# A change to a kernel

A Trainium2 kernel in Tile. Each change is traced through the code before it is run; then its result is given, and at the end why.

## The inputs

From the reference program:

~~~python
kernel_name = 'mk_adaln_d1_jaxref_r4_0a29e5'
_drawn_inputs = setup_inputs
def setup_inputs(seed: int=0):
    np.random.seed(seed)
    _w = jnp.asarray
    def _L0_attn_setup():
        import jax, jax.numpy as jnp
        import numpy as np
        B, C, L = (64, 128, 1024)
        key = jax.random.key(seed)
        x = jax.random.normal(key, (B, C, L), dtype=jnp.float32)
        return {'x': x}
    _L0_attn_in = _L0_attn_setup()
    def _L0_ffn_setup():
        import jax, jax.numpy as jnp
        import numpy as np
        D_MODEL = 1024
        D_FF = 2752
        key = jax.random.key(seed)
        k1, k2, k3, k4 = jax.random.split(key, 4)
        x = jax.random.normal(k1, (2, 512, D_MODEL), dtype=jnp.float32)
        W_gate = jax.random.normal(k2, (D_FF, D_MODEL), dtype=jnp.float32) * D_MODEL ** (-0.5)
        W_up = jax.random.normal(k3, (D_FF, D_MODEL), dtype=jnp.float32) * D_MODEL ** (-0.5)
        W_down = jax.random.normal(k4, (D_MODEL, D_FF), dtype=jnp.float32) * D_FF ** (-0.5)
        return {'x': x, 'W_gate': W_gate, 'W_up': W_up, 'W_down': W_down}
    _L0_ffn_in = _L0_ffn_setup()
    _L0_c = _w((lambda *s: np.random.randn(*s).astype(np.float32) * 0.05)(2, 1024))
    _L0_wmod = _w((lambda *s: np.random.randn(*s).astype(np.float32) * 0.05)(1024, 6 * 1024) * 1024 ** (-0.5))
    _d = {'L0_attn_x': _L0_attn_in['x'], 'L0_ffn_W_gate': _L0_ffn_in['W_gate'], 'L0_ffn_W_up': _L0_ffn_in['W_up'], 'L0_ffn_W_down': _L0_ffn_in['W_down'], 'L0_c': _L0_c, 'L0_wmod': _L0_wmod}
    _x0 = _d['L0_attn_x']
    _d['L0_attn_x'] = jax.random.normal(jax.random.fold_in(jax.random.key(seed), 1), (2, 2048, 1024), dtype=_x0.dtype)
    del _x0
    return _d
def setup_inputs(seed=0):
    import zlib
    import numpy as np
    out = dict(_drawn_inputs(seed))
    spreads = {}
    factors = {}
    for name, (base, spread) in spreads.items():
        noise = np.random.default_rng([zlib.crc32(name.encode()), seed]).standard_normal(out[name].shape)
        drawn = base * np.exp(spread * noise) if base else spread * noise
        out[name] = jnp.asarray(drawn.astype(out[name].dtype))
    for name, factor in factors.items():
        out[name] = (out[name] * factor).astype(out[name].dtype)
    return out
~~~

## The kernel

This version passes the check below. Parts that the changes do not touch are left out, as marked.

~~~python
from contextlib import ExitStack
import concourse.bass as bass
import concourse.tile as tile
from concourse import bass_isa, mybir
from concourse._compat import with_exitstack
from concourse.masks import make_identity
F32 = mybir.dt.float32
F16 = mybir.dt.float16
I32 = mybir.dt.int32
AF = mybir.ActivationFunctionType
ALU = mybir.AluOpType
AX = mybir.AxisListType
PSUM = bass.MemoryType.PSUM
DRAM = bass.MemoryType.DRAM
P = 128
D = 1024
KB = D // P
NTOK = 2048
NCH = NTOK // P
FF = 2752
NF = FF // P
FT = FF - NF * P
NP = NF // 2
KD = 20
KH = KD // 2
TU = 256
NU = NTOK // TU
# ... lines 28 to 30 left out
GU_STEPS = (("X", 1), ("Y", 6), ("Z", 5), ("X", 2), ("Y", 7), ("Z", 3), ("Y", 4))
DN_STEPS = (("X", 1), ("Z", 5), ("Y", 6), ("X", 2), ("Y", 7), ("Z", 3), ("Y", 4))
PARTS = ((0, 0), (0, 1), (1, 0))
@with_exitstack
def adaln_kernel(ctx, tc, x, xT, wgp, wg20, wgl, wd, wd20, wd21, wmod, cT, out, nunits=NU):
    nc = tc.nc
    V, S, G, T, Q = nc.vector, nc.scalar, nc.gpsimd, nc.tensor, nc.sync
    const = ctx.enter_context(tc.tile_pool(name="const", bufs=1))
    small = ctx.enter_context(tc.tile_pool(name="small", bufs=2))
    tmp = ctx.enter_context(tc.tile_pool(name="tmp", bufs=2))
    evp = ctx.enter_context(tc.tile_pool(name="evp", bufs=2))
    wp = ctx.enter_context(tc.tile_pool(name="wp", bufs=5))
    dr = ctx.enter_context(tc.tile_pool(name="dr", bufs=1, space=DRAM))
    ps = ctx.enter_context(tc.tile_pool(name="ps", bufs=2, space=PSUM))
    def ct(shape, name, dt=F32):
        return const.tile(shape, dt, tag=name, name=name)
    big = ct([P, 3, KB * 2 * TU], "big")
    hbt = ct([P, 8 * 4 * TU], "hbt")
# ... lines 49 to 56 stand in the diff
    zt = big[:, 2].rearrange("p (k n c) -> p k n c", k=KB, n=2)
    flat = lambda t: t.rearrange("p a b -> p (a b)")
    def xtile(u):
        return big[:, u % 2].rearrange("p (k n c) -> p k n c", k=KB, n=2)
    ident = ct([P, P], "ident")
    make_identity(nc, ident)
    ones = ct([P, P], "ones")
    V.memset(ones, 1.0 / D)
    epst = ct([P, 1], "epst")
    V.memset(epst, EPS)
    def pow2_tail(pe, s, inv):
        r = small.tile([P, 1], F32, tag="p2r", name="p2r")
        V.reciprocal(r, pe)
        V.tensor_single_scalar(s, r, KSC, ALU.mult)
        V.tensor_single_scalar(inv, pe, 1.0 / KSC, ALU.mult)
    def pow2_from_sumsq(col, s, inv):
        a = small.tile([P, 1], F32, tag="p2a", name="p2a")
        G.partition_all_reduce(a, col, P, bass_isa.ReduceOp.max)
        b = small.tile([P, 1], F32, tag="p2b", name="p2b")
        V.tensor_single_scalar(b, a, 1e-30, ALU.max)
        c = small.tile([P, 1], I32, tag="p2c", name="p2c")
        V.tensor_scalar(c, b.bitcast(I32), 1, 0x7F800000, ALU.logical_shift_right, ALU.bitwise_and)
        d = small.tile([P, 1], I32, tag="p2d", name="p2d")
        V.tensor_single_scalar(d, c, 0x20000000, ALU.add)
        pow2_tail(d.bitcast(F32), s, inv)
    def sumsq(src, col):
        n = src.shape[-1] * (src.shape[-2] if src.ndim > 2 else 1)
        j = evp.tile([P, D], BF16, tag="junk", name="junk", bufs=1)
        p = src.shape[0]
        jv = j[0:p, 0:n]
        if src.ndim > 2:
            jv = jv.rearrange("p (a b) -> p a b", a=src.shape[1])
        S.activation(jv, src, AF.Square, accum_out=col)
    def rsqrt(dst, v, shape, pool, tag):
        s = pool.tile(shape, F32, tag=tag, name=tag + "s")
        S.activation(s, v, AF.Sqrt, bias=epst)
        n = shape[-1]
        for o in range(0, n, P):
            V.reciprocal(dst[:, o:min(n, o + P)], s[:, o:min(n, o + P)])
        V.scalar_tensor_tensor(s, v, EPS, dst, ALU.add, ALU.mult)
# ... lines 97 to 104 stand in the diff
    S.activation(csT, csT, AF.Silu)
    nwm = [0]
    def mod_section(j):
        pm = [ps.tile([P, 512], F32, tag="Z", name=f"pm{j}_{h}") for h in range(2)]
        for kk in range(KB // 2):
            o = 4 * (nwm[0] % 5)
            nwm[0] += 1
            wm = H[:, o:o + 4].rearrange("p (k a) n c -> p k (a n c)", k=2)
            Q.dma_start(wm, wmod[2 * kk * P:(2 * kk + 2) * P, j * D:(j + 1) * D].rearrange("(k p) e -> p k e", p=P))
            for i in range(2):
                k = 2 * kk + i
                for h in range(2):
                    T.matmul(pm[h][0:2, :], csT[:, k, :], wm[:, i, h * 512:(h + 1) * 512],
                             start=k == 0, stop=k == KB - 1)
        row = [evp.tile([P, 512], F32, tag="ev", name=f"row{j}_{h}", bufs=3) for h in range(2)]
        for h in range(2):
            S.copy(row[h][0:2], pm[h][0:2, :])
        pt = ps.tile([P, KB, 2], F32, tag="X", name=f"pt{j}")
        for k in range(KB):
            T.transpose(pt[:, k, :], row[k // 4][0:2, (k % 4) * P:(k % 4 + 1) * P], ident[0:2, 0:2])
        m = ct([P, KB, 2], f"mod{j}")
        V.tensor_copy(m, pt)
        return m
    def gate(g):
        sg = small.tile([P, KB, 2], F32, tag="sg", name="sg")
        V.tensor_scalar(sg, g, 0.0, None, ALU.is_ge)
        V.tensor_scalar(sg, sg, 2.0, -1.0, ALU.mult, ALU.add)
        ab = small.tile([P, KB, 2], F32, tag="ab", name="ab")
        V.tensor_scalar(ab.bitcast(I32), g.bitcast(I32), 0x7FFFFFFF, None, ALU.bitwise_and)
        V.tensor_single_scalar(ab, ab, 0.25, ALU.max)
        V.tensor_tensor(g, ab, sg, ALU.mult)
    NG = NCH // 4
    mom0 = ct([P, KB, NG, 6], "mom0")
    s1 = ct([P, KB, NG], "s1")
    z11 = ct([P, KB, NG], "z11")
    z01 = ct([P, KB, NG], "z01")
# ... lines 141 to 143 left out
    mods = {}
    def load_group(g):
        xg = [xnat[2 * (g % 2) + n] for n in range(2)]
        for c in range(0, 4, 2):
            for n in range(2):
                t0 = (4 * g + c) * P
# ... lines 150 to 152 left out
    def stats(g):
        xg = xgs[g]
        tok = small.tile([P, 2, 2, 4], F32, tag="tok", name="tok")
        for c0 in range(0, 4, 2):
# ... lines 157 to 174 left out
            V.tensor_single_scalar(vv[:, 1], sm, 1.0 / D, ALU.mult)
            rg = small.tile([P, 4], F32, tag="rg", name="rg")
            rsqrt(rg, vv.rearrange("p n c -> p (n c)"), [P, 4], small, "rq")
            V.tensor_copy(tok[:, 0, :, cc], rg.rearrange("p (n c) -> p n c", n=2))
            for c in range(c0, c0 + 2):
                for n in range(2):
                    G.tensor_scalar(xg[n][:, c, :], xg[n][:, c, :], tok[:, 1, n, c:c + 1], tok[:, 0, n, c:c + 1],
                                    ALU.add, ALU.mult)
        p16 = ps.tile([P, P], F32, tag="st", name="p16")
        T.transpose(p16[0:16, :], tok.rearrange("p w n c -> p (w n c)"), ident)
        rows = evp.tile([P, 512], F32, tag="ev", name="rows", bufs=3)[0:16, 0:P]
        V.tensor_copy(rows, p16[0:16, :])
        Q.dma_start(stat[g].rearrange("w n (c p) -> (w n c) p", p=P), rows)
    def moments(g):
        xg = xgs[g]
        for k in range(KB):
            pz = [ps.tile([P, 512], F32, tag="XY"[n], name=f"pz{n}") for n in range(2)]
            for n in range(2):
                for c in range(4):
                    T.transpose(pz[n][:, c * P:(c + 1) * P], xg[n][:, c, k * P:(k + 1) * P], ident)
            V.bn_stats(out=mom0[:, k, g, :], in_=pz[0])
            z1 = evp.tile([P, 512], F32, tag="e1", name="z1")
            S.activation(z1, pz[1], AF.Copy, accum_out=s1[:, k, g:g + 1])
# ... lines 198 to 204 stand in the diff
    dgl = dr.tile([P, 2 * KB * P], F16, tag="dgl", name="dgl")
    dwd = {(m, i): dr.tile([P, 2 * KH * P], F16, tag=f"dwd{m}_{i}", name=f"dwd{m}_{i}")
# ... lines 207 to 270 stand in the diff
        Q.dma_start(r1[0:FT], wd21)
# ... lines 272 to 284 stand in the diff
        gb = mod_section(5)
        gate(gb)
        b1 = ct([P, KB, 2], "b1")
        V.tensor_single_scalar(b1, cb, 1.0, ALU.add)
        mx = small.tile([P, 2], F32, tag="mx", name="mx")
        V.tensor_reduce(mx[:, 0:1], b1.rearrange("p k n -> p (k n)"), AX.X, ALU.max, apply_absolute_value=True)
        V.tensor_reduce(mx[:, 1:2], sb.rearrange("p k n -> p (k n)"), AX.X, ALU.max, apply_absolute_value=True)
        V.scalar_tensor_tensor(mx[:, 0:1], mx[:, 0:1], 33.0, mx[:, 1:2], ALU.mult, ALU.add)
        ma = small.tile([P, 1], F32, tag="ma", name="ma")
        G.partition_all_reduce(ma, mx[:, 0:1], P, bass_isa.ReduceOp.max)
        V.tensor_single_scalar(ma, ma, 1e-15, ALU.max)
        pe = small.tile([P, 1], F32, tag="mpe", name="mpe")
        V.tensor_scalar(pe.bitcast(I32), ma.bitcast(I32), 0x7F800000, None, ALU.bitwise_and)
        sh = ct([P, 1], "sh")
        inv_h = ct([P, 1], "inv_h")
        pow2_tail(pe, sh, inv_h)
# ... lines 301 to 308 stand in the diff
        Q.dma_start(bct, stat[u // 2][:, :, u % 2 * TU:(u % 2 + 1) * TU].partition_broadcast(P))
        E = G if u else V
        nb = [bct[:, i].rearrange("p n c -> p (n c)").unsqueeze(1).broadcast_to([P, 2, 2 * TU]) for i in range(2)]
        f3 = lambda t: t.rearrange("p k n c -> p k (n c)")
        zf, xf = f3(z), f3(xt)
        for q in range(0, KB, 2):
            k = slice(q, q + 2)
            V.tensor_tensor(zf[:, k], xf[:, k], nb[1], ALU.add)
            V.tensor_tensor(zf[:, k], zf[:, k], nb[0], ALU.mult)
            yield
        new_acc = lambda: tmp.tile([P, 2 * TU], F32, tag="acc", name="acc", bufs=1)
        def total(acc):
            pm = ps.tile([P, 2 * TU], F32, tag="st", name="pst")
            T.matmul(pm, ones, acc, start=True, stop=True)
            return pm
        acc = new_acc()
# ... lines 325 to 332 stand in the diff
            yield
        pm = total(acc)
        mean = tmp.tile([P, 2 * TU], F32, tag="r2", name="mean")
        S.copy(mean, pm)
        yield
        acc = new_acc()
        for q in range(KB):
            V.tensor_tensor(zf[:, q], xf[:, q], mean, ALU.subtract)
            if q == 0:
                S.activation(acc, zf[:, q], AF.Square)
            else:
                sq = tmp.tile([P, 2 * TU], F32, tag="o", name="sq", bufs=3)
                S.activation(sq, zf[:, q], AF.Square)
                E.tensor_tensor(acc, acc, sq, ALU.add)
            if q % 2:
                yield
        pv = total(acc)
        r2 = tmp.tile([P, 2 * TU], F32, tag="r2", name="r2")
        rsqrt(r2, pv, [P, 2 * TU], tmp, "r2")
        yield
        r2 = r2.rearrange("p (n c) -> p n c", n=2)
        for n in range(2):
            for q in range(KB):
# ... lines 356 to 358 left out
                if q % 2:
                    yield
    def right_gu():
        b11, b12, b21, b22 = (zt[:, 4 * i:4 * i + 4, n] for i in range(2) for n in range(2))
        def op(i, src):
            S.copy(hb[:, i, 0], src)
            V.tensor_tensor(hb[:, i, 1], src, hb[:, i, 0], ALU.subtract)
        op(1, b11)
        V.tensor_tensor(b11, b12, b11, ALU.subtract)
        yield
        op(5, b11)
        V.tensor_tensor(b11, b22, b11, ALU.subtract)
        yield
        op(6, b11)
        op(2, b21)
        yield
        V.tensor_tensor(b21, b21, b11, ALU.subtract)
        op(0, b12)
        V.tensor_tensor(b12, b22, b12, ALU.subtract)
        yield
        op(7, b12)
        op(3, b22)
# ... lines 381 to 389 stand in the diff
        nf = min(2, NF - 2 * p)
        acc = {a: ps.tile([P, 2, TU], F32, tag=a, name=f"p{a}") for a in "XYZ"}
        pt = {a: acc[a][:, 0:nf] for a in "XYZ"}
        inv = inv_f[:, p:p + 1]
        et = lambda tag, **kw: evp.tile([P, 2, TU], F32, tag=tag, name=tag, **kw)[:, 0:nf]
        seen = set()
        for si, (a, i) in enumerate(GU_STEPS):
            w = ws(i).rearrange("p (h f k c) -> p h f k c", h=2, f=nf, k=4)
            for f in range(nf):
                for k in range(4):
                    for j, (wa, ha) in enumerate(PARTS):
                        T.matmul(pt[a][:, f], w[:, wa, f, k], hb[:, i, ha, k], start=a not in seen,
                                 stop=k == 3 and j == 2, skip_group_check=True)
                        seen.add(a)
            if si == 0:
                e1 = et("e1")
                S.copy(e1, pt["X"])
            if si == 1:
                u2 = et("ev", bufs=3)
                V.tensor_tensor(u2, pt["Y"], e1, ALU.add)
            if si == 2:
                e5 = et("e5", bufs=1)
                S.copy(e5, pt["Z"])
            if si == 3:
                sl = et("sil")
                S.activation(sl, pt["X"], AF.Silu, scale=inv)
            if si == 4:
                c22 = et("ev", bufs=3)
                V.tensor_tensor(c22, pt["Y"], e1, ALU.add)
                V.tensor_tensor(c22, c22, e5, ALU.add)
            if si == 5:
                V.tensor_tensor(u2, pt["Z"], u2, ALU.add)
                sr = et("sil")
                S.activation(sr, u2, AF.Silu, scale=inv)
                V.scalar_tensor_tensor(H[:, 2 * p:2 * p + nf, 1], c22, inv, sr, ALU.mult, ALU.mult)
            if si == 6:
                c21 = et("ev", bufs=3)
                V.tensor_tensor(c21, pt["Y"], e1, ALU.add)
# ... lines 428 to 441 stand in the diff
        up = evp.tile([P, 2, TU], F32, tag="ev", name="up", bufs=3)
        S.activation(sl[0:FT], pl[0:FT], AF.Silu, scale=inv[0:FT])
        S.activation(up[0:FT], pl[FT:P], AF.Copy, scale=inv[FT:P])
        V.memset(asq[:, NP + 1:NP + 2], 0.0)
        V.tensor_tensor(H[0:FT, NF], up[0:FT], sl[0:FT], ALU.mult)
        sumsq(H[0:FT, NF].rearrange("p n c -> p (n c)"), asq[0:FT, NP + 1:NP + 2])
    def unit(u, side, nxt):
        xt = xtile(u)
        asq = small.tile([P, NP + 2], F32, tag="asq", name="asq")
        sc = [small.tile([P, 1], F32, tag=f"sA{i}", name=f"sA{i}") for i in range(2)]
        iv = [small.tile([P, 1], F32, tag=f"iA{i}", name=f"iA{i}") for i in range(2)]
        def close_scale(i, lo, hi):
            c = small.tile([P, 1], F32, tag="cm", name="cm")
            V.tensor_reduce(c, asq[:, lo:hi], AX.X, ALU.max)
            pow2_from_sumsq(c, sc[i], iv[i])
        hq = {(i, n): H[:, KH * i:KH * (i + 1), n] for i in range(2) for n in range(2)}
        b11, b12, b21, b22 = hq[0, 0], hq[0, 1], hq[1, 0], hq[1, 1]
        CH = ((0, 4), (4, 7), (7, 10))
        def right_dn(si):
            i = DN_STEPS[si][1]
            dst = rot16[:, si % 2]
            for lo, hi in CH:
                c = lambda t: t[:, lo:hi]
                if i == 5:
                    G.tensor_tensor(c(b11), c(b12), c(b11), ALU.subtract)
                if i == 6:
                    G.tensor_tensor(c(b11), c(b22), c(b11), ALU.subtract)
                if i == 7:
                    G.tensor_tensor(c(b12), c(b22), c(b12), ALU.subtract)
                if i == 4:
# ... lines 472 to 499 stand in the diff
                    w = wtile(n, f"w{p}_{i}")
                    Q.dma_start(w, dgu[p, i])
                    return w
# ... lines 503 to 521 stand in the diff
                V.tensor_scalar(gbw[:, m], mods["gb"][:, m], inv_wd[:, m % 4:m % 4 + 1], None, ALU.mult)
            V.tensor_scalar(gbt, mods["gb"], inv_wd[:, 4:5], None, ALU.mult)
        cA = small.tile([P, KB, 2], F32, tag="cA", name="cA")
        cB = small.tile([P, KB, 2], F32, tag="cB", name="cB")
        V.tensor_scalar(cA, gbw, iv[0], None, ALU.mult)
        V.tensor_scalar(cB, gbt, iv[1], None, ALU.mult)
        acc = {(a, h): ps.tile([P, 2, TU], F32, tag=a, name=f"d{a}{h}") for a in "XYZ" for h in range(2)}
        def add_to(a, h, j, m, n):
            V.scalar_tensor_tensor(xt[:, m, n], acc[a, h][:, j], cA[:, m, n:n + 1], xt[:, m, n], ALU.mult, ALU.add)
        TO = {0: ("12", "21", "22"), 1: ("22",), 2: ("12",), 3: ("11",), 4: ("22",), 5: ("12",), 6: ("21",)}
        seen = set()
        for si, (a, i) in enumerate(DN_STEPS):
            if si + 1 < 7:
                right_dn(si + 1)
            else:
                for f in range(2):
                    n = FT if f else P
                    split(hp[0:n, f, 0], hp[0:n, f, 1], H[0:n, KD + f].rearrange("p n c -> p (n c)"), sc[1][0:n])
            for mm in range(4):
# ... lines 541 to 550 stand in the diff
                for to in TO[si]:
                    for j in range(2):
                        add_to(a, h, j, 2 * h + j + 4 * (to[0] == "2"), int(to[1] == "2"))
            if nxt is not None:
                if si < 4:
                    for _ in range(4):
                        run_gen(side)
                if si == 3:
                    for _ in side:
                        pass
                if si >= 4:
                    run_gen(nxt)
                    run_gen(nxt)
        for m in range(KB):
            pB = ps.tile([P, 2 * TU], F32, tag="XZ"[m % 2], name="pB")
# ... lines 566 to 596 stand in the diff
    stats(0)
    g0 = prep(0)
    stats(1)
    moments(0)
    load_group(2)
    mods[1] = mod_section(1)
    stats(2)
    moments(1)
    load_group(3)
    stats(3)
    moments(2)
    for _ in range(4):
# ... lines 609 to 675 stand in the diff
    A = np.ascontiguousarray
    x = A(L0_attn_x)
    n = NF * P
    gate = np.asarray(L0_ffn_W_gate)
    up = np.asarray(L0_ffn_W_up)
    down = np.asarray(L0_ffn_W_down)
    wm = np.stack([w[:n].reshape(NF, P, 2, 4, P).transpose(0, 4, 2, 3, 1) for w in (gate, up)], axis=2)
    wgp = A(wm[:2 * NP].reshape(NP, 2, P, 4, 4 * P).transpose(0, 2, 3, 1, 4).reshape(NP, P, 4, 8 * P))
    wg20 = A(wm[2 * NP].reshape(P, 4, 4 * P))
    wgl = A(np.concatenate([w[n:].reshape(FT, KB, P).transpose(2, 1, 0) for w in (gate, up)], axis=2).reshape(P, D))
    dT = down.T
    d6 = dT[:KD * P].reshape(2, KH, P, 2, 4, P).transpose(4, 2, 3, 0, 1, 5)
    return dict(
        x=x,
        xT=A(x.reshape(2, NU, TU, KB, P).transpose(1, 4, 3, 0, 2).reshape(NU, P, KB * 2 * TU)),
        wgp=wgp,
        wg20=wg20,
        wgl=wgl,
        wd=A(d6.reshape(4, P, 4, KH * P)),
        wd20=A(dT[KD * P:n].reshape(P, D)),
        wd21=A(dT[n:].reshape(FT, D)),
# ... lines 697 to 715 left out
~~~

## The check

Each version is built for the chip and then run in the instruction-level simulator with its race detector on. The run must end, and the outputs must be finite and agree with the reference within bounds. A version can fail by a data race, a semaphore race, a deadlock, NaN or inf, wrong values, a read of memory that it has not written, or a refusal by the build. The simulator fills memory that was never written with NaN and refuses most reads of bytes that still belong to an earlier tile. Tile gives a tile its slot at its first write; tiles of one tag take their slots in the order in which the code first writes them, while other ready work may be reordered; a deadlock over slots is found when the kernel is built. The race detector takes semaphore waits and drains, with what follows from them, as order. Queue order serves between TensorE's matmuls and transposes, except in the row-tile case below; on another engine it does not order a compute instruction's write after an earlier compute instruction's read, whatever the distance. It also counts as data races, when nothing orders them, two engines on one PSUM bank and 32-partition quadrant, reads included; two matmuls from different row tiles of one tiling mode into one bank and quadrant; and two Pool instructions in which different Q7 cores both read or both write the same 16 partitions, the cores being counted from each operand's start partition. A wait on an engine's compute instruction covers its earlier compute instructions. Most reads of SBUF or PSUM bytes last written under another tensor's name are refused, padding included.

## Change 1, to the kernel above

~~~diff
--- before.py
+++ after.py
@@ -49,8 +49,7 @@
     H = ct([P, NF + 1, 2, TU], "H")
     rot = ct([P, 2 * KH * TU], "rot")
     hp = ct([P, 2, 2, 2 * TU], "hp", F16)
-    wt20 = ct([P, 2, KB, P], "wt20", F16)
-    wt21 = ct([P, 2, KB, P], "wt21", F16)
+    wt = ct([P, 2, 2, KB, P], "wt", F16)
     bct = ct([P, 2, 2, TU], "bct")
     hb = hbt.bitcast(F16).rearrange("p (o h k c) -> p o h k c", o=8, h=2, k=4)
     rot16 = rot.bitcast(F16).rearrange("p (s h k c) -> p s h k c", s=2, h=2, k=KH)
@@ -97,8 +96,11 @@
         V.tensor_tensor(s, s, dst, ALU.mult)
         V.tensor_scalar(s, s, -0.5, 1.5, ALU.mult, ALU.add)
         V.tensor_tensor(dst, dst, s, ALU.mult)
-    def split(dst_hi, dst_lo, src, s):
-        S.activation(dst_hi, src, AF.Copy, scale=s)
+    def split(dst_hi, dst_lo, src, s, on_pool=False):
+        if on_pool:
+            G.tensor_scalar(dst_hi, src, s, 0.0, ALU.mult, ALU.add)
+        else:
+            S.activation(dst_hi, src, AF.Copy, scale=s)
         V.scalar_tensor_tensor(dst_lo, src, s, dst_hi, ALU.mult, ALU.subtract)
     csT = ct([P, KB, 2], "csT")
     Q.dma_start(csT, cT)
@@ -198,7 +200,10 @@
             sumsq(z1, z11[:, k, g:g + 1])
             pr = evp.tile([P, 512], F32, tag="sil", name="pr")
             V.tensor_tensor_reduce(pr, pz[0], z1, 1.0, 0.0, ALU.mult, ALU.add, accum_out=z01[:, k, g:g + 1])
+    s_gu = ct([P, NP + 2], "s_gu")
+    s_wd = ct([P, 1], "s_wd")
     inv_gu = ct([P, NP + 2], "inv_gu")
+    inv_f = ct([P, NP + 2], "inv_f")
     inv_wd = ct([P, 5], "inv_wd")
     dgu = {(p, i): dr.tile([P, 2 * min(2, NF - 2 * p) * 4 * P], F16, tag=f"dgu{p}_{i}", name=f"dgu{p}_{i}")
            for p in range(NP + 1) for i in range(1, 8)}
@@ -207,64 +212,78 @@
            for m in range(4) for i in range(1, 8)}
     def wtile(n, name):
         return wp.tile([P, 2 * KH * P], F16, tag="w", name=name)[:, 0:n]
-    hpf = hp.rearrange("p a b c -> p (a b c)").bitcast(F32)
-    class Left:
-        def __init__(self, q, s2, n, dst, inv, keep):
-            self.q, self.s2, self.n, self.dst, self.inv, self.keep = q, s2, n, dst, inv, keep
-            self.s = small.tile([P, 1], F32, tag="sw" + keep, name="sw")
-            self.w = {}
-        def load(self, src):
-            for i in range(4):
-                Q.dma_start(self.q[i], src[:, i])
-        def scale(self):
-            c = 1 if self.n <= D else 2
-            sq = small.tile([P, 4 * c], F32, tag="sqw" + self.keep, name="sqw")
-            n = self.n // c
-            for i in range(4 * c):
-                sumsq(self.q[i // c][:, i % c * n:(i % c + 1) * n], sq[:, i:i + 1])
-            c = small.tile([P, 1], F32, tag="sqc", name="sqc")
-            V.tensor_reduce(c, sq, AX.X, ALU.max)
-            pow2_from_sumsq(c, self.s, self.inv)
-        def build(self, i):
-            a11, a12, a21, a22 = self.q
-            if i == 6:
-                G.tensor_tensor(a21, a11, a21, ALU.subtract)
-                G.tensor_tensor(self.s2, a22, a21, ALU.subtract)
-            if i == 5:
-                G.tensor_tensor(a11, self.s2, a11, ALU.add)
-            if i == 3:
-                G.tensor_tensor(a12, a12, self.s2, ALU.subtract)
-            src = {1: a11, 2: a12, 3: a12, 4: a22, 5: a11, 6: self.s2, 7: a21}[i]
-            w = wtile(2 * self.n, "w0")
-            split(w[:, 0:self.n], w[:, self.n:], src, self.s)
-            Q.dma_start(self.dst(i), w)
-            return w
-    ORDER = [i for _, i in GU_STEPS]
-    def left_gu(p):
-        n = min(2, NF - 2 * p) * 4 * P
-        base = big[:, 1 + p % 2]
-        q = [base[:, i * D:i * D + n] for i in range(4)]
-        s2 = (hpf if p % 2 == 0 else H[:, 20:22].rearrange("p a b c -> p (a b c)"))[:, 0:n]
-        L = Left(q, s2, n, lambda i: dgu[p, i], inv_gu[:, p:p + 1], "g")
-        return L
     def gu_src(p):
         return wgp[p] if p < NP else wg20
-    def left_wd(m):
+    ORDER = [i for _, i in GU_STEPS]
+    PLAIN = {1: 0, 2: 1, 4: 3}
+    AHEAD0, AHEAD1 = 3, 4
+    def scale_of(sq, s, inv):
+        c = small.tile([P, 1], F32, tag="sqc", name="sqc")
+        V.tensor_reduce(c, sq, AX.X, ALU.max)
+        pow2_from_sumsq(c, s, inv)
+    def combine(q, i):
+        a11, a12, a21, a22 = q
+        if i == 6:
+            G.tensor_tensor(a21, a11, a21, ALU.subtract)
+            G.tensor_tensor(a22, a22, a21, ALU.subtract)
+        if i == 5:
+            G.tensor_tensor(a11, a22, a11, ALU.add)
+        if i == 3:
+            G.tensor_tensor(a12, a12, a22, ALU.subtract)
+        return {3: a12, 5: a11, 6: a22, 7: a21}[i]
+    class Pair:
+        def __init__(self, p, base):
+            self.p, self.n = p, min(2, NF - 2 * p) * 4 * P
+            self.q = [base[:, i * D:i * D + self.n] for i in range(4)]
+            self.s = s_gu[:, p:p + 1]
+            self.sq = small.tile([P, 4], F32, tag="sqp", name="sqp", bufs=3)
+            self.w = {}
+        def load(self):
+            for i in range(4):
+                Q.dma_start(self.q[i], gu_src(self.p)[:, i])
+        def sums(self, i):
+            sumsq(self.q[i], self.sq[:, i:i + 1])
+        def scale(self):
+            scale_of(self.sq, self.s, inv_gu[:, self.p:self.p + 1])
+            V.tensor_scalar(inv_f[:, self.p:self.p + 1], inv_gu[:, self.p:self.p + 1], mods["inv_h"], None, ALU.mult)
+        def block(self, i):
+            w = self.w[i] = wtile(2 * self.n, "wq")
+            split(w[:, 0:self.n], w[:, self.n:], self.q[i], self.s, on_pool=i % 2 == 1)
+            if i != 2:
+                Q.dma_start(dgu[self.p, (1, 2, 0, 4)[i]], w)
+        def operand(self, i):
+            w = self.w[i] = wtile(2 * self.n, "wo")
+            if i in PLAIN:
+                Q.dma_start(w, dgu[self.p, i])
+            else:
+                split(w[:, 0:self.n], w[:, self.n:], combine(self.q, i), self.s)
+                Q.dma_start(dgu[self.p, i], w)
+    def prep_wd():
         n = KH * P
+        h = n // 2
         q = [rot[:, i * n:(i + 1) * n] for i in range(4)]
-        return Left(q, q[3], n, lambda i: dwd[m, i], inv_wd[:, m:m + 1], "d")
-    def prep_left_over():
-        r = big[:, 1 + (NP + 1) % 2, 0:D]
-        Q.dma_start(r, wgl)
-        w = wtile(2 * D, "wl0")
-        sq = small.tile([P, 1], F32, tag="sq1", name="sq1")
-        sumsq(r, sq)
-        s = small.tile([P, 1], F32, tag="swl", name="swl")
-        pow2_from_sumsq(sq, s, inv_gu[:, NP + 1:NP + 2])
-        split(w[:, 0:D], w[:, D:], r, s)
-        Q.dma_start(dgl, w)
-        return w
-    def prep_wd_tail():
+        wf = wt.rearrange("p a b c d -> p (a b c d)")
+        place = [wf[:, i * n:(i + 1) * n] for i in range(3)] + [hp.rearrange("p a b c -> p (a b c)")[:, 0:n]]
+        nh = 0
+        for m in range(4):
+            for i in range(4):
+                Q.dma_start(q[i], wd[m][:, i])
+            yield
+            sq = small.tile([P, 8], F32, tag="sqd", name="sqd")
+            for i in range(4):
+                for g in range(2):
+                    sumsq(q[i][:, g * h:(g + 1) * h], sq[:, 2 * i + g:2 * i + g + 1])
+                if i % 2:
+                    yield
+            scale_of(sq, s_wd, inv_wd[:, m:m + 1])
+            for i in (4, 1, 2, 6, 5, 7, 3):
+                src = q[PLAIN[i]] if i in PLAIN else combine(q, i)
+                for g in range(2):
+                    w = place[nh % 4]
+                    nh += 1
+                    split(w[:, 0:h], w[:, h:n], src[:, g * h:(g + 1) * h], s_wd)
+                    Q.dma_start(dwd[m, i][:, g * n:(g + 1) * n], w)
+                yield
         r, r1 = rot[:, 0:D], rot[:, D:2 * D]
         V.memset(r1, 0.0)
         Q.dma_start(r, wd20)
@@ -272,13 +291,23 @@
         sq = small.tile([P, 2], F32, tag="sqt", name="sqt")
         for i, rr in enumerate((r, r1)):
             sumsq(rr, sq[:, i:i + 1])
-        q = small.tile([P, 1], F32, tag="sq1", name="sq1")
-        V.tensor_tensor(q, sq[:, 0:1], sq[:, 1:2], ALU.max)
-        s = small.tile([P, 1], F32, tag="swl", name="swt")
-        pow2_from_sumsq(q, s, inv_wd[:, 4:5])
-        for rr, ww in ((r, wt20), (r1, wt21)):
-            ww = ww.rearrange("p h m c -> p h (m c)")
-            split(ww[:, 0], ww[:, 1], rr, s)
+        scale_of(sq, s_wd, inv_wd[:, 4:5])
+        for i, rr in enumerate((r, r1)):
+            ww = wt[:, i].rearrange("p h m c -> p h (m c)")
+            split(ww[:, 0], ww[:, 1], rr, s_wd)
+        yield
+    def prep_left_over():
+        r = zt.rearrange("p k n c -> p (k n c)")[:, 0:D]
+        Q.dma_start(r, wgl)
+        w = wtile(2 * D, "wl0")
+        sq = small.tile([P, 1], F32, tag="sq1", name="sq1")
+        sumsq(r, sq)
+        s = small.tile([P, 1], F32, tag="swl", name="swl")
+        pow2_from_sumsq(sq, s, inv_gu[:, NP + 1:NP + 2])
+        V.tensor_scalar(inv_f[:, NP + 1:NP + 2], inv_gu[:, NP + 1:NP + 2], mods["inv_h"], None, ALU.mult)
+        split(w[:, 0:D], w[:, D:], r, s)
+        Q.dma_start(dgl, w)
+        return w
     def mod_b():
         sb = mod_section(3)
         cb = mod_section(4)
@@ -301,8 +330,8 @@
         V.tensor_scalar(b1, b1, sh, None, ALU.mult)
         V.tensor_scalar(sb, sb, sh, None, ALU.mult)
         mods.update(b1=b1, sb=sb, gb=gb, inv_h=inv_h)
-    alpha = ct([P, KB, 2, 2], "alpha")
-    beta = ct([P, KB, 2], "beta")
+    alpha = ct([P, 2, 2, KB], "alpha")
+    beta = ct([P, 2, KB], "beta")
     def prep(u):
         xt, z = xtile(u), zt
         Q.dma_start(xt.rearrange("p k n c -> p (k n c)"), xT[u])
@@ -325,8 +354,8 @@
         for q in range(KB):
             o = tmp.tile([P, 2, TU], F32, tag="o", name="o", bufs=3)
             for n in range(2):
-                S.activation(o[:, n], z[:, q, 0], AF.Identity, scale=alpha[:, q, n, 0:1], bias=beta[:, q, n:n + 1])
-                V.scalar_tensor_tensor(o[:, n], z[:, q, 1], alpha[:, q, n, 1:2], o[:, n], ALU.mult, ALU.add)
+                S.activation(o[:, n], z[:, q, 0], AF.Identity, scale=alpha[:, n, 0, q:q + 1], bias=beta[:, n, q:q + 1])
+                V.scalar_tensor_tensor(o[:, n], z[:, q, 1], alpha[:, n, 1, q:q + 1], o[:, n], ALU.mult, ALU.add)
             E.tensor_tensor(xt[:, q], xt[:, q], o, ALU.add)
             if q:
                 E.tensor_tensor(acc, xf[:, 0] if q == 1 else acc, xf[:, q], ALU.add)
@@ -381,9 +410,38 @@
         yield
         op(4, b21)
         yield
+    hb0 = hbt[:, 0:KB * 2 * TU].bitcast(F16).rearrange("p (h k c) -> p h k c", h=2, k=KB)
+    def right_gu_plain():
+        zf = zt.rearrange("p k n c -> p k (n c)")
+        for k in range(0, KB, 2):
+            kk = slice(k, k + 2)
+            S.copy(hb0[:, 0, kk], zf[:, kk])
+            V.tensor_tensor(hb0[:, 1, kk], zf[:, kk], hb0[:, 0, kk], ALU.subtract)
+    def gu_plain(p, tick, asq):
+        nf = min(2, NF - 2 * p)
+        inv = inv_f[:, p:p + 1]
+        pt = {(m, f): ps.tile([P, 2, TU], F32, tag="XYZ"[(4 * p + 2 * m + f) % 3], name=f"g{m}{f}")
+              for m in range(2) for f in range(nf)}
+        for i in range(4):
+            m, kh = i // 2, i % 2
+            w = pairs[p].w.pop(i).rearrange("p (h f k c) -> p h f k c", h=2, f=nf, k=4)
+            for f in range(nf):
+                for k in range(4):
+                    for j, (wa, ha) in enumerate(PARTS):
+                        T.matmul(pt[m, f].rearrange("p n c -> p (n c)"), w[:, wa, f, k], hb0[:, ha, 4 * kh + k],
+                                 start=kh == 0 and k == 0 and j == 0, stop=kh == 1 and k == 3 and j == 2)
+            if kh:
+                for f in range(nf):
+                    if m == 0:
+                        sil = evp.tile([P, 2, TU], F32, tag="ev", name="silp", bufs=3)
+                        S.activation(sil, pt[m, f], AF.Silu, scale=inv)
+                        pt["s", f] = sil
+                    else:
+                        V.scalar_tensor_tensor(H[:, 2 * p + f], pt[m, f], inv, pt["s", f], ALU.mult, ALU.mult)
+            tick(i)
+        sumsq(H[:, 2 * p:2 * p + nf].rearrange("p f n c -> p (f n c)"), asq[:, p:p + 1])
     def run_gen(g):
         return next(g, 0) != 0
-    inv_f = ct([P, NP + 2], "inv_f")
     gbw = ct([P, KB, 2], "gbw")
     gbt = ct([P, KB, 2], "gbt")
     def gu_pair(u, p, ws, asq, tick):
@@ -428,14 +486,15 @@
                 V.scalar_tensor_tensor(H[:, 2 * p:2 * p + nf, 0], c21, inv, sl, ALU.mult, ALU.mult)
             tick(si)
         sumsq(H[:, 2 * p:2 * p + nf].rearrange("p f n c -> p (f n c)"), asq[:, p:p + 1])
-    def gu_left_over(w, asq):
+    def gu_left_over(u, w, asq):
         pl = ps.tile([P, 2, TU], F32, tag="X", name="pl")
         w = w.rearrange("p (h k c) -> p h k c", h=2, k=KB)
-        for n in range(2):
+        for n in range(2 if u else 1):
             for k in range(KB):
                 o = ((1, 0), (2, 3))[k // 4][n]
                 for j, (wa, ha) in enumerate(PARTS):
-                    T.matmul(pl[:, n], w[:, wa, k], hb[:, o, ha, k % 4], start=n == 0 and k == 0 and j == 0,
+                    T.matmul(pl[:, n] if u else pl.rearrange("p n c -> p (n c)"), w[:, wa, k],
+                             hb[:, o, ha, k % 4] if u else hb0[:, ha, k], start=n == 0 and k == 0 and j == 0,
                              stop=k == KB - 1 and j == 2, skip_group_check=True)
         inv = inv_f[:, NP + 1:NP + 2]
         sl = evp.tile([P, 2, TU], F32, tag="sil", name="sil")
@@ -472,28 +531,36 @@
                     G.tensor_tensor(c(b21), c(b21), c(b11), ALU.subtract)
                 src = c({1: b11, 5: b11, 6: b11, 2: b21, 7: b12, 3: b22, 4: b21}[i])
                 split(dst[:, 0, lo:hi], dst[:, 1, lo:hi], src, sc[0])
-        if u == 0:
-            wd_gen = wd_prep()
-            over = []
+        wd_gen = prep_wd()
+        over = []
         for p in range(NP + 1):
             if u == 0:
-                V.tensor_scalar(inv_f[:, p:p + 1], inv_gu[:, p:p + 1], mods["inv_h"], None, ALU.mult)
-                cur = lefts[p]
-                def ws(i):
-                    return cur.w.pop(i)
-                def tick(si):
-                    if si == 0 and p + 1 <= NP:
-                        lefts[p + 1].scale()
-                    build_next(7 * p + si + 1 + AHEAD)
-                    if si == 7 - 1 - AHEAD and p + 2 <= NP:
-                        lefts[p + 2] = left_gu(p + 2)
-                        lefts[p + 2].load(gu_src(p + 2))
+                def tick(i):
+                    build0(4 * p + i + 1 + AHEAD0)
+                    if p + 2 <= NP and i == 3 - AHEAD0:
+                        pairs[p + 2] = Pair(p + 2, big[:, 1 + p % 2])
+                        pairs[p + 2].load()
+                    if p + 1 <= NP:
+                        if 0 < i < 3:
+                            pairs[p + 1].sums(2 * i - 2)
+                            pairs[p + 1].sums(2 * i - 1)
+                        if i == 2:
+                            pairs[p + 1].scale()
                     run_gen(wd_gen)
                     if p == NP:
-                        if si == 0:
+                        if i == 0:
                             over.append(prep_left_over())
-                        if si >= 7 - 1 - AHEAD:
-                            run_gen(side)
+                        run_gen(side)
+                gu_plain(p, tick, asq)
+            elif u == 1:
+                def tick(si):
+                    build1(7 * p + si + 1 + AHEAD1)
+                    if si == 5 - AHEAD1 and p + 2 <= NP:
+                        pairs[p + 2] = Pair(p + 2, rot if p % 2 == 0 else big[:, 2])
+                        pairs[p + 2].load()
+                    if p >= 9:
+                        run_gen(side)
+                gu_pair(u, p, pairs[p].w.pop, asq, tick)
             else:
                 def ws(i):
                     n = 2 * min(2, NF - 2 * p) * 4 * P
@@ -503,19 +570,18 @@
                 def tick(si):
                     if si % 3 == 0:
                         run_gen(side)
-            gu_pair(u, p, ws, asq, tick)
+                gu_pair(u, p, ws, asq, tick)
             if p == NP - 1:
                 close_scale(0, 0, NP)
         if u == 0:
             for _ in wd_gen:
                 pass
             w = over[0]
-            V.tensor_scalar(inv_f[:, NP + 1:NP + 2], inv_gu[:, NP + 1:NP + 2], mods["inv_h"], None, ALU.mult)
         else:
             w = wtile(2 * D, "wl")
             Q.dma_start(w, dgl)
         right_dn(0)
-        gu_left_over(w, asq)
+        gu_left_over(u, w, asq)
         close_scale(1, NP, NP + 2)
         if u == 0:
             for m in range(KB):
@@ -541,10 +607,10 @@
                 h, j = mm // 2, mm % 2
                 w = wtile(2 * KH * P, f"wd{i}_{mm}")
                 Q.dma_start(w, dwd[mm, i])
-                w = w.rearrange("p (h k c) -> p h k c", h=2, k=KH)
+                w = w.rearrange("p (g h k c) -> p g h k c", g=2, h=2, k=KH // 2)
                 for k in range(KH):
                     for jj, (wa, ha) in enumerate(PARTS):
-                        T.matmul(acc[a, h][:, j], w[:, wa, k], rot16[:, si % 2, ha, k], start=(a, h) not in seen,
+                        T.matmul(acc[a, h][:, j], w[:, k // 5, wa, k % 5], rot16[:, si % 2, ha, k], start=(a, h) not in seen,
                                  stop=k == KH - 1 and jj == 2, skip_group_check=True)
                         seen.add((a, h))
             for h in range(2):
@@ -566,31 +632,19 @@
             for i in range(6):
                 k, (wa, ha) = i // 3, PARTS[i % 3]
                 n = FT if k else P
-                T.matmul(pB, (wt20, wt21)[k][0:n, wa, m, :], hp[0:n, k, ha, :], start=i == 0, stop=i == 5)
+                T.matmul(pB, wt[0:n, k, wa, m, :], hp[0:n, k, ha, :], start=i == 0, stop=i == 5)
             for n in range(2):
                 V.scalar_tensor_tensor(xt[:, m, n], pB[:, n * TU:(n + 1) * TU], cB[:, m, n:n + 1], xt[:, m, n],
                                        ALU.mult, ALU.add)
             if m % 2:
                 Q.dma_start(out[u][:, m - 1:m + 1], xt[:, m - 1:m + 1].rearrange("p m n c -> p m (n c)"))
-    def build_next(g):
-        p, si = g // 7, g % 7
-        if p <= NP:
-            lefts[p].w[ORDER[si]] = lefts[p].build(ORDER[si])
-    def wd_prep():
-        for m in range(4):
-            L = left_wd(m)
-            L.load(wd[m])
-            yield
-            L.scale()
-            yield
-            for i in (4, 1, 2, 6, 5, 7, 3):
-                L.build(i)
-                yield
-                yield
-        prep_wd_tail()
-        yield
-    AHEAD = 3
-    lefts = {0: left_gu(0)}
+    def build0(g):
+        if g // 4 <= NP:
+            pairs[g // 4].block(g % 4)
+    def build1(g):
+        if g // 7 <= NP:
+            pairs[g // 7].operand(ORDER[g % 7])
+    pairs = {0: Pair(0, big[:, 1])}
     mods[0] = mod_section(0)
     load_group(0)
     load_group(1)
@@ -609,67 +663,75 @@
         next(g0)
     moments(3)
     mods[2] = mod_section(2)
-    lefts[0].load(gu_src(0))
-    lefts[0].scale()
+    pairs[0].load()
+    for i in range(4):
+        pairs[0].sums(i)
     sa, ca, ga = mods[0], mods[1], mods[2]
-    S0 = ct([P, KB], "S0")
-    S1 = ct([P, KB], "S1")
-    Z = {(i, j): ct([P, KB], f"Z{i}{j}") for i, j in ((0, 0), (0, 1), (1, 1))}
+    nk = lambda t: t.rearrange("p k n -> p n k")
+    bn = lambda t: nk(t).unsqueeze(2).broadcast_to([P, 2, 2, KB])
+    bm = lambda t: nk(t).unsqueeze(1).broadcast_to([P, 2, 2, KB])
+    four = lambda name: ct([P, 2, 2, KB], name)
+    a1 = ct([P, KB, 2], "a1")
+    V.tensor_single_scalar(a1, ca, 1.0, ALU.add)
+    gate(ga)
+    aa = four("aa")
+    V.tensor_tensor(aa, bn(a1), bm(a1), ALU.mult)
+    hs = ct([P, KB, 2], "hs")
+    V.tensor_single_scalar(hs, sa, NTOK / 2.0, ALU.mult)
+    eye = four("eye")
+    V.memset(eye, 0.0)
+    for n in range(2):
+        V.memset(eye[:, n, n], 1.0)
+    Sz = ct([P, KB, 2], "Sz")
+    Zz = four("Zz")
     mv0 = ct([P, KB, 2], "mv0")
     for k in range(KB):
         V.bn_aggr(out=mv0[:, k, :], in_=mom0[:, k])
-    V.tensor_single_scalar(S0, mv0[:, :, 0], float(NTOK), ALU.mult)
-    V.tensor_tensor(Z[0, 0], mv0[:, :, 0], mv0[:, :, 0], ALU.mult)
-    V.tensor_tensor(Z[0, 0], Z[0, 0], mv0[:, :, 1], ALU.add)
-    V.tensor_single_scalar(Z[0, 0], Z[0, 0], float(NTOK), ALU.mult)
-    V.tensor_reduce(S1, s1, AX.X, ALU.add)
-    V.tensor_reduce(Z[1, 1], z11, AX.X, ALU.add)
-    V.tensor_reduce(Z[0, 1], z01, AX.X, ALU.add)
-    Sn = (S0, S1)
-    a1 = ct([P, KB, 2], "a1")
-    V.tensor_single_scalar(a1, ca, 1.0, ALU.add)
-    gate(ga)
-    Gm = {}
-    t0 = ct([P, KB], "gt0")
-    t1 = ct([P, KB], "gt1")
-    for i, j in ((0, 0), (0, 1), (1, 1)):
-        g = Gm[i, j] = Gm[j, i] = ct([P, KB], f"G{i}{j}")
-        V.tensor_tensor(g, Z[i, j], a1[:, :, i], ALU.mult)
-        V.tensor_tensor(g, g, a1[:, :, j], ALU.mult)
-        for p, q in ((i, j), (j, i)):
-            V.tensor_tensor(t0, Sn[p], a1[:, :, p], ALU.mult)
-            V.tensor_tensor(t0, t0, sa[:, :, q], ALU.mult)
-            V.tensor_tensor(g, g, t0, ALU.add)
-        V.tensor_tensor(t0, sa[:, :, i], sa[:, :, j], ALU.mult)
-        V.scalar_tensor_tensor(g, t0, float(NTOK), g, ALU.mult, ALU.add)
-    isq = float(NTOK) ** -0.5
-    for n in range(2):
-        e = [ct([P, KB], f"e{n}{m}") for m in range(2)]
-        V.tensor_tensor(t0, Gm[n, 0], Gm[n, 1], ALU.max)
-        for m in range(2):
-            V.tensor_tensor(e[m], Gm[n, m], t0, ALU.subtract)
-            S.activation(e[m], e[m], AF.Exp, scale=isq)
-        V.tensor_tensor(t1, e[0], e[1], ALU.add)
-        V.reciprocal(t1, t1)
-        for m in range(2):
-            V.tensor_tensor(e[m], e[m], t1, ALU.mult)
-            if m == n:
-                V.tensor_single_scalar(e[m], e[m], 1.0, ALU.add)
-            V.tensor_tensor(e[m], e[m], ga[:, :, n], ALU.mult)
-            V.tensor_tensor(alpha[:, :, n, m], e[m], a1[:, :, m], ALU.mult)
-            V.tensor_tensor(e[m], e[m], sa[:, :, m], ALU.mult)
-        V.tensor_tensor(beta[:, :, n], e[0], e[1], ALU.add)
+    V.tensor_single_scalar(Sz[:, :, 0], mv0[:, :, 0], float(NTOK), ALU.mult)
+    V.tensor_tensor(Zz[:, 0, 0], mv0[:, :, 0], mv0[:, :, 0], ALU.mult)
+    V.tensor_tensor(Zz[:, 0, 0], Zz[:, 0, 0], mv0[:, :, 1], ALU.add)
+    V.tensor_single_scalar(Zz[:, 0, 0], Zz[:, 0, 0], float(NTOK), ALU.mult)
+    V.tensor_reduce(Sz[:, :, 1], s1, AX.X, ALU.add)
+    V.tensor_reduce(Zz[:, 1, 1], z11, AX.X, ALU.add)
+    V.tensor_reduce(Zz[:, 0, 1], z01, AX.X, ALU.add)
+    V.tensor_copy(Zz[:, 1, 0], Zz[:, 0, 1])
+    V.tensor_tensor(Zz, Zz, aa, ALU.mult)
+    V.tensor_tensor(Sz, Sz, a1, ALU.mult)
+    V.tensor_tensor(Sz, Sz, hs, ALU.add)
+    us = four("us")
+    V.tensor_tensor(us, bn(Sz), bm(sa), ALU.mult)
+    V.tensor_tensor(Zz, Zz, us, ALU.add)
+    V.tensor_tensor(Zz, Zz, us.rearrange("p n m k -> p m n k"), ALU.add)
+    mx = ct([P, 2, KB], "gmx")
+    over_m = lambda t: t.unsqueeze(2).broadcast_to([P, 2, 2, KB])
+    V.tensor_tensor(mx, Zz[:, :, 0], Zz[:, :, 1], ALU.max)
+    V.tensor_tensor(Zz, Zz, over_m(mx), ALU.subtract)
+    S.activation(Zz, Zz, AF.Exp, scale=float(NTOK) ** -0.5)
+    V.tensor_tensor(mx, Zz[:, :, 0], Zz[:, :, 1], ALU.add)
+    V.reciprocal(mx, mx)
+    V.tensor_tensor(Zz, Zz, over_m(mx), ALU.mult)
+    V.tensor_tensor(Zz, Zz, eye, ALU.add)
+    V.tensor_tensor(Zz, Zz, bn(ga), ALU.mult)
+    V.tensor_tensor(alpha, Zz, bm(a1), ALU.mult)
+    V.tensor_tensor(us, Zz, bm(sa), ALU.mult)
+    V.tensor_tensor(beta, us[:, :, 0], us[:, :, 1], ALU.add)
     mod_b()
+    pairs[0].scale()
+    for i in range(AHEAD0 + 1):
+        build0(i)
     for _ in g0:
         pass
-    for i in range(AHEAD + 1):
-        build_next(i)
-    lefts[1] = left_gu(1)
-    for _ in right_gu():
-        pass
-    lefts[1].load(gu_src(1))
+    right_gu_plain()
+    pairs[1] = Pair(1, big[:, 2])
+    pairs[1].load()
     for u in range(nunits):
         last = u + 1 == nunits
+        if u == 1:
+            pairs.update({p: Pair(p, big[:, 2] if p else rot) for p in range(2)})
+            for p in range(2):
+                pairs[p].load()
+            for i in range(AHEAD1 + 1):
+                build1(i)
         unit(u, iter(()) if last else prep(u + 1), None if last else right_gu())
 def layouts(L0_attn_x, L0_ffn_W_gate, L0_ffn_W_up, L0_ffn_W_down, L0_c, L0_wmod):
     import numpy as np
~~~

### Trace

1. Hunks in order.
 - `wt20`/`wt21` merge into `wt`.
 - `split` gains a Pool path.
 - `s_gu`, `s_wd` and `inv_f` become const tiles.
 - `Left` is replaced by `Pair`, `combine` and `prep_wd`. `dwd` tiles get a (g h k c) layout, and the staging areas are `wt` and `hp`.
 - `prep_left_over` stages in `zt`.
 - `alpha`/`beta` are re-laid, and `prep` reads them by the new indices.
 - `right_gu_plain` and `gu_plain` are new, on `hb0` and PSUM tags X/Y/Z.
 - `gu_left_over` takes `u`.
 - `unit` gets three branches with `build0`/`build1` lookahead on tag "w".
 - Down matmuls re-index `w` and `wt`.
 - The softmax setup is vectorised. Unit 1 reloads the pairs into `rot` and `big[:, 2]`.

2. Sizes. `wt` holds 2·2·8·128 = 4096 fp16 elements, the same total as the two old tiles. `place` takes three pieces of n = 1280 (3840 ≤ 4096), plus 1280 of the 2048 elements in `hp`. `q` in `rot` ends at 4·1280 = 5120 = 2·10·256. New const tiles are tens of bytes per partition, so no space sum is needed.

3. `dwd` layout. The writer fills `dwd[m, i][:, g*n:(g+1)*n]` with hi 640 then lo 640, 640 being five blocks of 128. The reader uses `"p (g h k c)"` with g=2, h=2, k=5 and indexes `w[:, k // 5, wa, k % 5]`. For k=0 that is g0,k0; for k=7, g1,k2; for k=9, g1,k4. They agree.

4. `combine` against the old `build`. For 6: a21 = a11−a21, then a22 = a22−a21, the old s2. For 5: a11 = s2+a11. For 3: a12 = a12−s2. For 7: a21. In `prep_wd` the order is 4, 1, 2, 6, so the plain quarters are read before a22 is overwritten. In unit 1, operand 4 comes from `dgu`, into which `block(3)` put a22 by `(1, 2, 0, 4)[i]`. Values are kept.

5. Pool split: `G.tensor_scalar(dst_hi, src, s, 0.0, ALU.mult, ALU.add)` has SBUF operands only (`q`, the `wq` tile, a [P,1] scalar). GPSIMD cannot access PSUM, and this call does not touch it. Each core handles its own partitions, with no cross-partition read. It is legal.

6. `gu_plain` PSUM. Tags for p=0 are X, Y, Z, X; for p=1 (offset 4) Y, Z, X, Y; for p=10 (40%3=1, nf=1) Y then Z. Each tile is one 2 KiB bank, two slots per tag, eight banks with "st". Group p,m,f starts at kh=0,k=0,j=0 and ends at kh=1,k=3,j=2 in its own bank, so no `start` clears another open group.

7. Slots of tag "w", bufs=5. Before unit 0, `for i in range(AHEAD0 + 1): build0(i)` builds blocks 0 to 3 of pair 0, four slots. At p=0 the matmuls of block 0 are issued, then `tick(0)` builds one more; at most five tiles are held. In unit 1, `AHEAD1 + 1` = 5 tiles fill all slots, and operand 0 is consumed before `build1(5)`. No slot cycle shows.

8. Scales in unit 0: is `s_gu[:, p]` written before each `block` that reads it? Writer: `scale()` calls `scale_of(self.sq, self.s, ...)`, whose `pow2_tail` writes `s`. Reader: `split(..., self.q[i], self.s, on_pool=i % 2 == 1)`.
 - Pair 0: `pairs[0].sums(i)` for four i, then after `mod_b()` `pairs[0].scale()`, then `build0(0..3)`. This writes column 0 only, before its readers.
 - Pair 1: `pairs[1] = Pair(1, big[:, 2])` and `pairs[1].load()` run, with neither sums nor scale.
 - Unit 0, p=0, tick(0): the first line is `build0(4 * p + i + 1 + AHEAD0)` = `build0(4)`. `4 // 4` = 1 ≤ NP = 10, so `pairs[1].block(0)` runs. It reads `s_gu[:, 1:2]`.
 - tick(1): `build0(5)` → `pairs[1].block(1)`, then sums 0 and 1.
 - tick(2): `build0(6)` → `block(2)`, then sums 2 and 3, and only then `pairs[1].scale()`.
 - tick(3): `build0(7)` → `block(3)`, the first block after the scale.

9. Could another write fill that column? The printed uses of `s_gu` are `s_gu = ct([P, NP + 2], "s_gu")` and `self.s = s_gu[:, p:p + 1]`. No memset touches it. The load for p+2 and the prologue do not call `scale`. Lines left out inside the passing code cannot name `s_gu`, which is new. Tile follows traced order, so the later write of column 1 becomes a write after the read and cannot move ahead of it. The same holds for a middle pair: at p=5, `build0(24)` reads column 6 before `scale` at i=2. At p=9, `build0(40)` reads column 10 early. At p=10, `build0(44)` gives 11 > NP and does nothing. Ten of eleven pairs are affected.

10. What the read meets. `s_gu` is a const-pool tile with its own tag and bufs=1. Its slot exists because column 0 was written, while column 1 has never been written and holds the NaN fill. `block(0)` is an even block, so the ScalarE activation takes this as its `scale`. The `scalar_tensor_tensor` for the low half reads it too. Every weight of the block would become NaN and go to `dgu[1, 1]` and the matmuls.

11. Remaining places, briefly. `right_gu_plain` reads `zt` before `pairs[1].load()` overwrites `big[:, 2]`, in traced order. `inv_f` is written by each `scale` after `mods["inv_h"]` exists, and `gu_plain(p)` runs after the scale of pair p. `prep_left_over` at p=10 writes `zt`, last held by pair 9, whose blocks are built. In unit 1, `prep(2)` starts writing `zt` at p=9 after `build1(68)`, the last combine of pair 9. Operand 69 is plain and comes from `dgu`.

12. Setup algebra. `hs` is sa·NTOK/2. us[n,m] = (S·a1 + N/2·sa)[n]·sa[m], and adding its transpose gives both cross terms plus N·sa·sa, as before. `Zz` is fully written, [1,0] by the copy from [0,1]. `alpha` and `beta` are written before `prep`'s reads in the `for _ in g0` drain, provided the four earlier `next(g0)` calls stay in the four yields of its first loop, as they do (KB/2 = 4).

13. Weighing. Layout, slots, banks and algebra hold. The fault of step 8 is certain on every schedule and comes in the first tick of unit 0: `pairs[1].block(0)` reads a scale column that nothing has written. The forecast is a failure by that never-written read; the nearest alternative is that the same event is reported as NaN.

Verdict before the run: it reads memory that it has not written, or goes out of bounds (chance of passing: 3 in 100).

### Result

The version read memory that it had not written, or went out of bounds.

~~~text
RuntimeError: Attempt to read data for sbuf tensor s_gu_102 (id: 21) accessed memory that's uninitialized
~~~

## Trying a fix

Step 8 found this fault: the never-written read of `s_gu` in the message is `pairs[1].block(0)`, run by `build0(4)`, reading column 1 before `pairs[1].scale()`. Each scale must come one pair earlier, with pair 1 scaled in the prologue.

~~~diff
--- before.py
+++ after.py
@@ -541,10 +541,10 @@
                         pairs[p + 2] = Pair(p + 2, big[:, 1 + p % 2])
                         pairs[p + 2].load()
-                    if p + 1 <= NP:
+                    if p + 2 <= NP:
                         if 0 < i < 3:
-                            pairs[p + 1].sums(2 * i - 2)
-                            pairs[p + 1].sums(2 * i - 1)
+                            pairs[p + 2].sums(2 * i - 2)
+                            pairs[p + 2].sums(2 * i - 1)
                         if i == 2:
-                            pairs[p + 1].scale()
+                            pairs[p + 2].scale()
                     run_gen(wd_gen)
                     if p == NP:
@@ -725,4 +725,7 @@
     pairs[1] = Pair(1, big[:, 2])
     pairs[1].load()
+    for i in range(4):
+        pairs[1].sums(i)
+    pairs[1].scale()
     for u in range(nunits):
         last = u + 1 == nunits
~~~

Pair p+2 is loaded in `tick(0)` of p and scaled in `tick(2)`, before `block(0)` of that pair in the next `tick(0)`. The prologue covers pairs 0 and 1, so all eleven columns are written before use. No tile is added, and each `sq` is filled and reduced before the next pair's. The remaining risk is a fault in later code that the first stop hid, such as the unit 1 reloads or the `wt` staging. Chance of passing: 82 in 100.

The patched version passed the check.

The run confirms the cure: in unit 0 every scale now precedes its pair's first block. It does not test either hunk alone, and the patched version was not run on a chip. "Each scale must come one pair earlier" is too strong. Pair 0's was in place, and sums and scale of `pairs[p + 1]` ahead of `build0` in `tick(0)` would also give the order. Given up is slack between a pair's load and its sums.

## Why change 1 failed

A scale operand such as this one must be written before its first read, by the order of the code; this comes from the code and the message. In the passing kernel, `lefts[p + 1].scale()` ran at `si == 0`, before any block of pair p+1 was built (first at si=3).

By the code, a chip would be harmed: in each of pairs 1 to 10, three of the four blocks would be scaled by leftover SBUF bytes, while `inv_f` would undo a different scale.

The trace in hindsight. The forecast was right, by the real cause. Steps 8 and 9 decided it, by running `build0` against `scale()` and finding no other writer of column 1.

Four details are false. Step 9 says that the prologue does not call `scale`; it calls `pairs[0].scale()`, as step 8 has it, and that call writes column 0 only. Step 6 says for p=10 "Y then Z"; with nf=1 the tags are 40%3=1, Y, and 42%3=0, X. Step 1 says that `inv_f` becomes a const tile; it already was one, and the change only moves it up. Step 2 says that the new const tiles are tens of bytes per partition; `aa`, `eye`, `Zz` and `us` take 2·2·8·4 = 128 bytes each. Nothing in the verdict rests on them.

The result settles that bytes of `s_gu` were unwritten when read, and that the simulator refuses the read rather than reporting NaN, the alternative of step 13. The pass of the patched version bears out that these were the columns read ahead of `scale()`, and no second fault showed behind them.

To carry over. When a lookahead loop is rewritten so that a block is built several steps ahead, write out the first trips and check that every value a block reads is written before that block, and that what the value is computed from is written before it in turn.
